# Edge slots trimmed to 49 chunks with a ragged last partition, and the log-sum-exp backward phase rescheduled with its aggregate add folded into the matmul group

A Trainium2 kernel in raw Bass, reviewed for correctness before it was run.

## The reference

~~~python
import numpy as np
import jax
import jax.numpy as jnp
def _softmax(x, axis=-1):
    return jax.nn.softmax(x, axis=axis)
def _gelu(x):
    return jax.nn.gelu(x, approximate=True)
def _silu(x):
    return jax.nn.silu(x)
def _sigmoid(x):
    return jax.nn.sigmoid(x)
def _layernorm(x, axis=-1, eps=1e-05):
    m = jnp.mean(x, axis=axis, keepdims=True)
    v = jnp.var(x, axis=axis, keepdims=True)
    return (x - m) / jnp.sqrt(v + eps)
def _scatter_add(tgt, idx, src, axis=0):
    return tgt.at[idx].add(src)
def _segment_sum(src, seg, n):
    return jax.ops.segment_sum(src, seg, n)
kernel_name = 'mk_gnn_resnorm_d4_gnn_r64_8f1290'
def setup_inputs(seed: int=0):
    np.random.seed(seed)
    _w = jnp.asarray
    def _rec_inputs():
        import jax
        import jax.numpy as jnp
        _gk = jax.random.key(seed)
        x = -0.000202 + 1 * jax.random.normal(jax.random.fold_in(_gk, 1), (100000, 128), jnp.float32)
        src = jax.random.randint(jax.random.fold_in(_gk, 2), (25000,), 0, 100000, jnp.int32)
        dst = jnp.minimum((100000 * jax.random.uniform(jax.random.fold_in(_gk, 3), (25000,)) ** 2.0).astype(jnp.int32), 99999)
        _o = jnp.argsort(dst, stable=True)
        src = src[_o]
        dst = dst[_o]
        return (x, src, dst)
    x, src, dst = _rec_inputs()
    def _L0_gnn_setup():
        import jax, jax.numpy as jnp
        import numpy as np
        N_NODES = 50000
        N_EDGES = 25000
        HIDDEN = 128
        HEADS = 8
        PER_HEAD = HIDDEN // HEADS
        NEG_SLOPE = 0.2
        key = jax.random.key(seed)
        ks = jax.random.split(key, 7)
        feat = jax.random.normal(ks[0], (N_NODES, HIDDEN), dtype=jnp.float32)
        src = jax.random.randint(ks[1], (N_EDGES,), 0, N_NODES, dtype=jnp.int32)
        dst = jax.random.randint(ks[2], (N_EDGES,), 0, N_NODES, dtype=jnp.int32)
        W = jax.random.normal(ks[3], (HIDDEN, HEADS * PER_HEAD), dtype=jnp.float32) / np.sqrt(HIDDEN)
        attn_l = jax.random.normal(ks[4], (HEADS, PER_HEAD), dtype=jnp.float32) / np.sqrt(PER_HEAD)
        attn_r = jax.random.normal(ks[5], (HEADS, PER_HEAD), dtype=jnp.float32) / np.sqrt(PER_HEAD)
        bias = jnp.zeros((HEADS * PER_HEAD,), dtype=jnp.float32)
        return {'feat': feat, 'src': src, 'dst': dst, 'W': W, 'attn_l': attn_l, 'attn_r': attn_r, 'bias': bias}
    _L0_gnn_all = _L0_gnn_setup()
    _L0_gnn_in = {k: v for k, v in _L0_gnn_all.items() if k in ('W', 'attn_l', 'attn_r', 'bias')}
    del _L0_gnn_all
    def _L1_gnn_setup():
        import jax, jax.numpy as jnp
        import numpy as np
        K = 4
        ROUTIT = 6
        EPS = 1e-12
        def l2norm(v):
            n = jnp.linalg.norm(v, axis=-1, keepdims=True)
            return v / jnp.maximum(n, EPS)
        key = jax.random.key(seed)
        k1, k2, k3, k4 = jax.random.split(key, 4)
        n, in_dim = (100000, 128)
        m = 25000
        d = K * 32
        x = jax.random.normal(k1, (n, in_dim), dtype=jnp.float32)
        src_trg = jax.random.randint(k2, (2, m), 0, n, dtype=jnp.int64)
        lim = 1.0 / np.sqrt(in_dim)
        W = jax.random.uniform(k3, (d, in_dim), minval=-lim, maxval=lim, dtype=jnp.float32)
        b = jax.random.uniform(k4, (d,), minval=-lim, maxval=lim, dtype=jnp.float32)
        return {'x': x, 'src_trg': src_trg, 'W': W, 'b': b}
    _L1_gnn_all = _L1_gnn_setup()
    _L1_gnn_in = {k: v for k, v in _L1_gnn_all.items() if k in ('W', 'b')}
    del _L1_gnn_all
    def _L2_gnn_setup():
        import jax, jax.numpy as jnp
        import numpy as np
        NUM_STEPS = 1
        def _seg_mean(vals, idx, num_nodes):
            s = jax.ops.segment_sum(vals, idx, num_segments=num_nodes)
            cnt = jax.ops.segment_sum(jnp.ones((vals.shape[0],), vals.dtype), idx, num_segments=num_nodes)
            return s / jnp.maximum(cnt, 1.0)[:, None]
        def _gru_cell(a, h, w_ih, w_hh, b_ih, b_hh):
            gi = a @ w_ih.T + b_ih
            gh = h @ w_hh.T + b_hh
            H = h.shape[1]
            i_r, i_z, i_n = (gi[:, :H], gi[:, H:2 * H], gi[:, 2 * H:])
            h_r, h_z, h_n = (gh[:, :H], gh[:, H:2 * H], gh[:, 2 * H:])
            r = jax.nn.sigmoid(i_r + h_r)
            z = jax.nn.sigmoid(i_z + h_z)
            n = jnp.tanh(i_n + r * h_n)
            return (1.0 - z) * n + z * h
        key = jax.random.key(seed)
        ks = jax.random.split(key, 8)
        N, E, H = (100000, 10000, 128)
        sc = 1.0 / np.sqrt(H)
        feat = jax.random.normal(ks[0], (N, H), jnp.float32)
        src = jax.random.randint(ks[1], (E,), 0, N, jnp.int32)
        dst = jax.random.randint(ks[2], (E,), 0, N, jnp.int32)
        W_in = jax.random.normal(ks[3], (H, H), jnp.float32) * sc
        W_out = jax.random.normal(ks[4], (H, H), jnp.float32) * sc
        w_ih = jax.random.normal(ks[5], (3 * H, 2 * H), jnp.float32) * sc
        w_hh = jax.random.normal(ks[6], (3 * H, H), jnp.float32) * sc
        return {'feat': feat, 'src': src, 'dst': dst, 'W_in': W_in, 'b_in': jnp.zeros((H,), jnp.float32), 'W_out': W_out, 'b_out': jnp.zeros((H,), jnp.float32), 'w_ih': w_ih, 'w_hh': w_hh, 'b_ih': jnp.zeros((3 * H,), jnp.float32), 'b_hh': jnp.zeros((3 * H,), jnp.float32)}
    _L2_gnn_all = _L2_gnn_setup()
    _L2_gnn_in = {k: v for k, v in _L2_gnn_all.items() if k in ('W_in', 'b_in', 'W_out', 'b_out', 'w_ih', 'w_hh', 'b_ih', 'b_hh')}
    del _L2_gnn_all
    def _L3_gnn_setup():
        import jax, jax.numpy as jnp
        import numpy as np
        TAU = 1.0
        EPS = 1e-30
        LN_EPS = 1e-05
        def _scatter_logsumexp(src, index, dim_size):
            scaled = src.astype(jnp.float32) / TAU
            mx = jax.ops.segment_max(scaled, index, num_segments=dim_size)
            exp_val = jnp.exp(scaled - mx[index])
            sum_exp = jax.ops.segment_sum(exp_val, index, num_segments=dim_size)
            out = TAU * (mx + jnp.log(jnp.maximum(sum_exp, EPS)))
            deg = jax.ops.segment_sum(jnp.ones_like(index, dtype=jnp.int32), index, num_segments=dim_size)
            return jnp.where((deg > 0)[:, None], out, 0.0)
        key = jax.random.key(seed)
        ks = jax.random.split(key, 5)
        N, E, D_in, D_out = (50000, 12500, 128, 128)
        x = jax.random.normal(ks[0], (N, D_in), dtype=jnp.float32)
        edge_src = jax.random.randint(ks[1], (E,), 0, N, dtype=jnp.int64)
        edge_dst = jax.random.randint(ks[2], (E,), 0, N, dtype=jnp.int64)
        W = jax.random.normal(ks[3], (2 * D_in, D_out), dtype=jnp.float32) * (1.0 / np.sqrt(2 * D_in))
        b = jnp.zeros((D_out,), dtype=jnp.float32)
        gamma = jnp.ones((D_out,), dtype=jnp.float32)
        beta = jnp.zeros((D_out,), dtype=jnp.float32)
        return {'x': x, 'edge_src': edge_src, 'edge_dst': edge_dst, 'W': W, 'b': b, 'gamma': gamma, 'beta': beta}
    _L3_gnn_all = _L3_gnn_setup()
    _L3_gnn_in = {k: v for k, v in _L3_gnn_all.items() if k in ('W', 'b', 'gamma', 'beta')}
    del _L3_gnn_all
    return {'x': x, 'src': src, 'dst': dst, 'L0_gnn_W': _L0_gnn_in['W'], 'L0_gnn_attn_l': _L0_gnn_in['attn_l'], 'L0_gnn_attn_r': _L0_gnn_in['attn_r'], 'L0_gnn_bias': _L0_gnn_in['bias'], 'L1_gnn_W': _L1_gnn_in['W'], 'L1_gnn_b': _L1_gnn_in['b'], 'L2_gnn_W_in': _L2_gnn_in['W_in'], 'L2_gnn_b_in': _L2_gnn_in['b_in'], 'L2_gnn_W_out': _L2_gnn_in['W_out'], 'L2_gnn_b_out': _L2_gnn_in['b_out'], 'L2_gnn_w_ih': _L2_gnn_in['w_ih'], 'L2_gnn_w_hh': _L2_gnn_in['w_hh'], 'L2_gnn_b_ih': _L2_gnn_in['b_ih'], 'L2_gnn_b_hh': _L2_gnn_in['b_hh'], 'L3_gnn_W': _L3_gnn_in['W'], 'L3_gnn_b': _L3_gnn_in['b'], 'L3_gnn_gamma': _L3_gnn_in['gamma'], 'L3_gnn_beta': _L3_gnn_in['beta']}
def reference(x, src, dst, L0_gnn_W, L0_gnn_attn_l, L0_gnn_attn_r, L0_gnn_bias, L1_gnn_W, L1_gnn_b, L2_gnn_W_in, L2_gnn_b_in, L2_gnn_W_out, L2_gnn_b_out, L2_gnn_w_ih, L2_gnn_w_hh, L2_gnn_b_ih, L2_gnn_b_hh, L3_gnn_W, L3_gnn_b, L3_gnn_gamma, L3_gnn_beta):
    import jax
    import jax.numpy as jnp
    def _L0_gnn_ref(feat, src, dst, W, attn_l, attn_r, bias):
        import jax, jax.numpy as jnp
        import numpy as np
        N_NODES = 50000
        N_EDGES = 25000
        HIDDEN = 128
        HEADS = 8
        PER_HEAD = HIDDEN // HEADS
        NEG_SLOPE = 0.2
        N = feat.shape[0]
        z = (feat @ W).reshape(N, HEADS, PER_HEAD)
        el = jnp.einsum('nhp,hp->nh', z, attn_l)
        er = jnp.einsum('nhp,hp->nh', z, attn_r)
        e = jax.nn.leaky_relu(el[src] + er[dst], negative_slope=NEG_SLOPE)
        emax = jax.ops.segment_max(e, dst, num_segments=N)
        emax = jnp.where(jnp.isfinite(emax), emax, 0.0)
        a = jnp.exp(e - emax[dst])
        denom = jax.ops.segment_sum(a, dst, num_segments=N)
        msg = z[src] * a[:, :, None]
        agg = jax.ops.segment_sum(msg, dst, num_segments=N)
        out = agg / jnp.maximum(denom, 1e-09)[:, :, None]
        out = out + bias.reshape(1, HEADS, PER_HEAD)
        return out.reshape(N, HEADS * PER_HEAD)
    def _L1_gnn_ref(x, src_trg, W, b):
        import jax, jax.numpy as jnp
        import numpy as np
        K = 4
        ROUTIT = 6
        EPS = 1e-12
        def l2norm(v):
            n = jnp.linalg.norm(v, axis=-1, keepdims=True)
            return v / jnp.maximum(n, EPS)
        n = x.shape[0]
        d = W.shape[0]
        dd = d // K
        src, trg = (src_trg[0], src_trg[1])
        h = x @ W.T + b
        h = l2norm(h.reshape(n, K, dd))
        z = h[src]
        c = h
        for _ in range(ROUTIT):
            p = jnp.sum(z * c[trg], axis=2)
            p = jax.nn.softmax(p, axis=1)
            ws = p[:, :, None] * z
            c = c.at[trg].add(ws)
            c = l2norm(c)
        return c.reshape(n, d)
    def _L2_gnn_ref(feat, src, dst, W_in, b_in, W_out, b_out, w_ih, w_hh, b_ih, b_hh):
        import jax, jax.numpy as jnp
        import numpy as np
        NUM_STEPS = 1
        def _seg_mean(vals, idx, num_nodes):
            s = jax.ops.segment_sum(vals, idx, num_segments=num_nodes)
            cnt = jax.ops.segment_sum(jnp.ones((vals.shape[0],), vals.dtype), idx, num_segments=num_nodes)
            return s / jnp.maximum(cnt, 1.0)[:, None]
        def _gru_cell(a, h, w_ih, w_hh, b_ih, b_hh):
            gi = a @ w_ih.T + b_ih
            gh = h @ w_hh.T + b_hh
            H = h.shape[1]
            i_r, i_z, i_n = (gi[:, :H], gi[:, H:2 * H], gi[:, 2 * H:])
            h_r, h_z, h_n = (gh[:, :H], gh[:, H:2 * H], gh[:, 2 * H:])
            r = jax.nn.sigmoid(i_r + h_r)
            z = jax.nn.sigmoid(i_z + h_z)
            n = jnp.tanh(i_n + r * h_n)
            return (1.0 - z) * n + z * h
        N = feat.shape[0]
        h = feat
        for _ in range(NUM_STEPS):
            feat_in = h @ W_in.T + b_in
            feat_out = h @ W_out.T + b_out
            a_in = _seg_mean(feat_in[src], dst, N)
            a_out = _seg_mean(feat_out[dst], src, N)
            a = jnp.concatenate((a_in, a_out), axis=1)
            h = _gru_cell(a, h, w_ih, w_hh, b_ih, b_hh)
        return h
    def _L3_gnn_ref(x, edge_src, edge_dst, W, b, gamma, beta):
        import jax, jax.numpy as jnp
        import numpy as np
        TAU = 1.0
        EPS = 1e-30
        LN_EPS = 1e-05
        def _scatter_logsumexp(src, index, dim_size):
            scaled = src.astype(jnp.float32) / TAU
            mx = jax.ops.segment_max(scaled, index, num_segments=dim_size)
            exp_val = jnp.exp(scaled - mx[index])
            sum_exp = jax.ops.segment_sum(exp_val, index, num_segments=dim_size)
            out = TAU * (mx + jnp.log(jnp.maximum(sum_exp, EPS)))
            deg = jax.ops.segment_sum(jnp.ones_like(index, dtype=jnp.int32), index, num_segments=dim_size)
            return jnp.where((deg > 0)[:, None], out, 0.0)
        N = x.shape[0]
        src_feat = x[edge_src]
        agg = _scatter_logsumexp(src_feat, edge_dst, N)
        h = jnp.concatenate([x, agg], axis=-1) @ W + b
        mean = jnp.mean(h, axis=-1, keepdims=True)
        var = jnp.var(h, axis=-1, keepdims=True)
        h = (h - mean) * jax.lax.rsqrt(var + LN_EPS) * gamma + beta
        return jax.nn.relu(h)
    edge_index = jnp.stack([src, dst])
    x = _layernorm(x + _L0_gnn_ref(x, src, dst, L0_gnn_W, L0_gnn_attn_l, L0_gnn_attn_r, L0_gnn_bias), axis=-1)
    x = _layernorm(x + _L1_gnn_ref(x, edge_index, L1_gnn_W, L1_gnn_b), axis=-1)
    x = _layernorm(x + _L2_gnn_ref(x, src, dst, L2_gnn_W_in, L2_gnn_b_in, L2_gnn_W_out, L2_gnn_b_out, L2_gnn_w_ih, L2_gnn_w_hh, L2_gnn_b_ih, L2_gnn_b_hh), axis=-1)
    x = _layernorm(x + _L3_gnn_ref(x, src, dst, L3_gnn_W, L3_gnn_b, L3_gnn_gamma, L3_gnn_beta), axis=-1)
    return x
_drawn_inputs = setup_inputs
def setup_inputs(seed=0):
    import zlib
    import numpy as np
    out = dict(_drawn_inputs(seed))
    spreads = {'L0_gnn_bias': (0.0, 0.1),
     'L2_gnn_b_in': (0.0, 0.662),
     'L2_gnn_b_out': (0.0, 0.616),
     'L2_gnn_b_ih': (0.0, 0.1),
     'L2_gnn_b_hh': (0.0, 0.395),
     'L3_gnn_b': (0.0, 0.1),
     'L3_gnn_gamma': (1.0, 0.2),
     'L3_gnn_beta': (0.0, 0.1)}
    factors = {'L0_gnn_attn_r': 3.581, 'L1_gnn_b': 3.192}
    for name, (base, spread) in spreads.items():
        noise = np.random.default_rng([zlib.crc32(name.encode()), seed]).standard_normal(out[name].shape)
        drawn = base * np.exp(spread * noise) if base else spread * noise
        out[name] = jnp.asarray(drawn.astype(out[name].dtype))
    for name, factor in factors.items():
        out[name] = (out[name] * factor).astype(out[name].dtype)
    return out
~~~

## The kernel before

This version passed the check below.

Parts that the change does not touch are left out, as marked.

~~~python
import numpy as np
from contextlib import ExitStack, contextmanager
import concourse.bass as bass
from concourse import mybir
F32 = mybir.dt.float32
BF16 = mybir.dt.bfloat16
I32 = mybir.dt.int32
ALU = mybir.AluOpType
ACT = mybir.ActivationFunctionType
AX = mybir.AxisListType.X
P = 128
D = 128
N = 100000
E = 25000
K = 4
CH = K * P
NCH = 2 * -(-E // (2 * CH))
SLOTS = NCH * CH
T = SLOTS // P
HEADS, PER_HEAD = 8, 16
GROUPS, PER_GROUP = 4, 32
ROUTINGS = 6
LN_EPS = 1e-5
OUTSIDE = 1 << 20
RADIX_BITS = (6, 6, 5)
NEG = -1e30
AW = D + 4
class Step:
    CREDIT = 4
    def __init__(self, sem):
        self.sem = sem
    def wait(self, eng, chunk, back=0):
        eng.wait_ge(self.sem, chunk + (self.CREDIT + 1 - back))
class Dma:
    def __init__(self, sems, each, primed):
# ... lines 36 to 44 left out
class Phase:
# ... lines 46 to 49 left out
    def sb(self, name, shape, dt=F32):
        return self.ctx.enter_context(self.nc.sbuf_tensor(f"{self.name}_{name}", shape, dt))
    def ps(self, name, shape, dt=F32):
        return self.ctx.enter_context(self.nc.psum_tensor(f"{self.name}_ps_{name}", shape, dt))
    def sem(self, name):
        s = self.nc.alloc_semaphore(f"{self.name}_{name}")
# ... lines 56 to 70 left out
                    eng.dma_start(self.primer[0][row], self.primer[1][row]).then_inc(s, 16)
                row += 1
        if who == "sp":
            for s in self.steps:
                eng.sem_inc(s.sem, Step.CREDIT)
    def close(self):
        self.ctx.close()
        self.nc.clear_and_free_semaphores(self.sems)
        self.nc.all_engine_barrier()
def chunks(eng, n=NCH):
    with eng.Fori(0, n // 2) as i:
        for u in range(2):
            yield 2 * i + u, i, u
def rank_and_scatter(nc, primer, name, shift, bits, load, table_out, iota_in, tri_in, ones_in, unsorted):
    B = 1 << bits
    SC = 10
    ph = Phase(nc, name, primer)
    pairs = ph.sb("pairs", [P, T, 2], I32)
    dig_i = ph.sb("dig_i", [P, T], I32)
    dig = ph.sb("dig", [P, T])
    onehot = ph.sb("onehot", [P, B, T], BF16)
    count = ph.sb("count", [P, B, T])
    iota = ph.sb("iota", [P, B])
    tri = ph.sb("tri", [P, P])
    ones = ph.sb("ones", [P, P])
    ends = ph.sb("ends", [P, B])
    before = ph.sb("before", [P, B])
    held = ph.sb("held", [P, B])
    cum = ph.sb("cum", [P, B])
    base = ph.sb("base", [P, B])
    rank = ph.sb("rank", [P, T])
# ... lines 102 to 111 left out
    with nc.Block() as block:
        @block.sync
        def _(sp):
            with sp.If(sp.value_load(unsorted[0:1, 0:1], min_val=0, max_val=SLOTS) > 0):
                ph.prime(sp, "sp")
                for dst, src in ((iota[:], iota_in[:, 0:B]), (tri[:], tri_in), (ones[:], ones_in)):
                    sp.dma_start(dst, src).then_inc(loaded, 16)
                n_loads[0] = 3 + load(sp, pairs, loaded)
        @block.vector
# ... lines 121 to 151 left out
        def _(pe):
            with pe.If(pe.value_load(unsorted[0:1, 0:1], min_val=0, max_val=SLOTS) > 0):
                pe.wait_ge(loaded, 48)
                pe.wait_ge(counted, 1)
                nc.tensor.matmul(ps_below[:], tri[:], held[:], start=True, stop=True)
                nc.tensor.matmul(ps_total[:], ones[:], held[:], start=True, stop=True).then_inc(summed, 1)
        @block.gpsimd
        def _(pool):
            with pool.If(pool.value_load(unsorted[0:1, 0:1], min_val=0, max_val=SLOTS) > 0):
                ph.prime(pool, "pool")
                pool.wait_ge(ranked, 1)
                for c, i, u in chunks(pool, T // SC):
                    scattered.wait_before(pool, i, u)
                    nc.gpsimd.tensor_copy(st_rank[:, u], rank_i[:, bass.ds(c * SC, SC)])
                    nc.gpsimd.tensor_copy(st_pair[:, u], pairs[:, bass.ds(c * SC, SC), :]).then_inc(staged, 1)
                    pool.wait_ge(staged, c + 1)
                    pool.sem_inc(passed, 1)
                    for k in range(SC):
                        nc.gpsimd.indirect_dma_start(
                            table_out, bass.IndirectOffsetOnAxis(ap=st_rank[:, u, k:k + 1], axis=0),
                            st_pair[:, u, k], None).then_inc(scattered.sems[u], 16)
                scattered.wait_all(pool, T // SC)
    ph.close()
def check_order(nc, primer, load, table, ones_in, unsorted):
# ... lines 176 to 183 left out
    with nc.Block() as block:
        @block.sync
        def _(sp):
            n_loads[0] = 1 + load(sp, pairs, loaded)
            sp.dma_start(ones[:], ones_in).then_inc(loaded, 16)
            sp.wait_ge(loaded, 16 * n_loads[0])
            sp.dma_start(flat, pairs[:]).then_inc(stored, 16)
            sp.wait_ge(stored, 16)
            sp.wait_ge(cleared, 1)
            sp.dma_start(after[0:P - 1], flat[1:P, 0]).then_inc(turned, 16)
        @block.vector
        def _(dve):
            v = nc.vector
            v.memset(after[:], N).then_inc(cleared, 1)
            dve.wait_ge(loaded, 16 * n_loads[0])
            v.tensor_copy(key[:, 0:T], pairs[:, :, 0]).then_inc(link_s, 1)
            dve.wait_ge(turned, 16)
            v.tensor_copy(key[:, T:T + 1], after[:, 0:1]).then_inc(link_s, 1)
            dve.wait_ge(link_s, 2)
            v.tensor_tensor(above[:], key[:, 0:T], key[:, 1:T + 1], ALU.is_gt).then_inc(link_s, 1)
            dve.wait_ge(link_s, 3)
            v.tensor_reduce(count[:], above[:], AX, ALU.add).then_inc(counted, 1)
            dve.wait_ge(totalled, 1)
            v.tensor_copy(unsorted[:], ps_total[:]).then_inc(link_s, 1)
            dve.wait_ge(link_s, 4)
        @block.tensor
        def _(pe):
            pe.wait_ge(loaded, 16 * n_loads[0])
            pe.wait_ge(counted, 1)
            nc.tensor.matmul(ps_total[:], ones[:], count[:], start=True, stop=True).then_inc(totalled, 1)
    ph.close()
def sort_edges(nc, primer, src, dst, tables, consts, unsorted):
    own = E // T
    def load_inputs(sp, pairs, loaded):
        sp.dma_start(pairs[own:P], consts["padding"][own:P]).then_inc(loaded, 16)
        with nc.allow_non_contiguous_dma(reason="interleaves the edge list once"):
            sp.dma_start(pairs[0:own, :, 0], dst.rearrange("(p t) -> p t", t=T)).then_inc(loaded, 16)
            sp.dma_start(pairs[0:own, :, 1], src.rearrange("(p t) -> p t", t=T)).then_inc(loaded, 16)
        return 3
    def load_table(table):
        def load(sp, pairs, loaded):
            sp.dma_start(pairs[:], table.rearrange("(p t) w -> p t w", t=T)).then_inc(loaded, 16)
            return 1
        return load
    loads = [load_inputs, load_table(tables[0]), load_table(tables[1])]
    outs = [tables[0], tables[1], tables[0]]
    check_order(nc, primer, loads[0], tables[0], consts["ones"], unsorted)
    shift = 0
    for n, bits in enumerate(RADIX_BITS):
        rank_and_scatter(nc, primer, f"sort{n}", shift, bits, loads[n], outs[n], consts["iota"], consts["tri"], consts["ones"],
                         unsorted)
        shift += bits
def slot_tables(nc, primer, table, masks, lists, src_row, idx, src_col):
    ph = Phase(nc, "slots", primer)
# ... lines 238 to 247 left out
    with nc.Block() as block:
        @block.sync
        def _(sp):
            sp.dma_start(pairs[:], flat).then_inc(loaded, 16)
            sp.wait_ge(cleared, 1)
            sp.dma_start(edge[1:P, 0], flat[0:P - 1, T - 1]).then_inc(loaded, 16)
# ... lines 254 to 295 left out
U = 4
# ... lines 297 to 316 left out
def wait_other(step, eng, chunk, ahead, n):
    if not isinstance(chunk, int):
        step.wait(eng, chunk, back=-ahead)
    elif chunk + ahead >= 0:
        step.wait(eng, min(chunk + ahead, n - 1))
def row_scale(nc, out, src, mv, rstd, k=K):
    for j in range(k):
        last = nc.vector.tensor_scalar(out[:, j], src[:, j], mv[:, j, 0:1], rstd[:, j:j + 1], ALU.subtract, ALU.mult)
    return last
def spread(row):
    return row[None, :].to_broadcast([P, row.shape[0]])
NG = -(-N // CH) // 2 * 2 + (-(-N // CH)) % 2 * 2
assert NG * CH >= N and (NG - 1) * CH < N
def group_rows(table, c):
    start = N - CH if isinstance(c, int) and c == NG - 1 else c * CH
    return table[bass.ds(start, CH)].rearrange("(p k) d -> p k d", k=K)
def row_stats(nc, src, stats, k=K):
    for j in range(k):
        last = nc.vector.bn_stats(stats[:, j], src[:, j])
# ... lines 336 to 340 left out
def dense_first(nc, primer, x, x1, x2, w1t, bias0, b1, ident, small, tables_to_clear):
    ph = Phase(nc, "d1", primer)
    W = ph.sb("w", [P, D]); B0 = ph.sb("b0", [P, D]); B1 = ph.sb("b1", [P, D]); I = ph.sb("i", [P, P])
# ... lines 344 to 359 left out
    DEPTH = STORE
    with nc.Block() as block:
# ... lines 362 to 411 left out
        def _(dve):
# ... lines 413 to 415 left out
            for tick in ticks(dve, NG, DEPTH, peeled=1):
# ... lines 417 to 438 left out
                for c, i, u in tick.at(NORM0):
                    s["biased"].wait(dve, c)
                    row_stats(nc, xb[:, u], st[:, u, 0]).then_inc(s["measured0"].sem, 1)
                for c, i, u in tick.at(HB):
                    s["h_made"].wait(dve, c)
                    s["h_normed"].wait(dve, c, back=U)
                    s["squared"].wait(dve, c, back=U)
                    v.tensor_tensor(h[:, u], ps_h[:, u % 2], B1[:, None, :].to_broadcast([P, K, D]), ALU.add).then_inc(s["h_biased"].sem, 1)
                for c, i, u in tick.at(NORM0):
                    s["measured0"].wait(dve, c)
                    dve.sem_inc(passed, 1)
                    row_moments(nc, st[:, u, 0], mv[:, u, 0]).then_inc(s["moved0"].sem, 1)
                for c, i, u in tick.at(RSTD1):
                    s["scaled1"].wait(dve, c)
                    s["x2_made"].wait(dve, c, back=U)
                    v.scalar_tensor_tensor(shift[:, u], mv[:, u, 1, :, 0], -1.0, rstd[:, u, 1], ALU.mult, ALU.mult).then_inc(s["shifted"].sem, 1)
        @block.scalar
        def _(act):
# ... lines 457 to 459 left out
            for tick in ticks(act, NG, DEPTH, peeled=1):
                for c, i, u in tick.at(SUM):
                    s["h_biased"].wait(act, c)
                    s["reduced"].wait(act, c, back=U)
                    a.activation(sq[:, u], h[:, u], ACT.Square).then_inc(s["squared"].sem, 1)
# ... lines 465 to 484 left out
                for c, i, u in tick.at(SCALE):
                    s["shifted"].wait(act, c)
                    stored2.wait_before(act, i, u)
                    for k in range(K):
                        last = a.activation(x2r[:, u, k], y[:, u, k], ACT.Identity, scale=rstd[:, u, 1, k:k + 1], bias=shift[:, u, k:k + 1])
                    last.then_inc(s["x2_made"].sem, 1)
                for c, i, u in tick.at(X1):
                    s["x1_turned"].wait(act, c)
                    s["h_made"].wait(act, c, back=U)
                    a.copy(x1t[:, u], ps_t[:, u % 2]).then_inc(s["x1t_made"].sem, 1)
        @block.tensor
        def _(pe):
            pe.wait_ge(consts, 80)
            for tick in ticks(pe, NG, DEPTH, peeled=1):
                for c, i, u in tick.at(HB):
                    s["x1t_made"].wait(pe, c)
                    s["h_biased"].wait(pe, c, back=2)
                    for k in range(K):
                        last = nc.tensor.matmul(ps_h[:, u % 2, k], x1t[:, u, k * P:(k + 1) * P], W[:], start=True, stop=True)
# ... lines 504 to 511 left out
SRC, DST, FIRST, LAST, SRC_OUT = range(5)
# ... lines 513 to 535 left out
def gat_forward(nc, primer, x, idx, masks, w0, wt0, al, ar, bo16, ident, zt, l0t, xd0):
    ph = Phase(nc, "g0", primer)
    W = ph.sb("w", [P, D]); WT = ph.sb("wt", [P, D]); B16 = ph.sb("b16", [P, P]); I = ph.sb("i", [P, P])
# ... lines 539 to 551 left out
    TURN, MAKE, COPY, SCAN, STORE = 2, 3, 4, 5, 6
    DEPTH = STORE
# ... lines 554 to 647 left out
def gat_backward(nc, primer, idx, masks, bias0, sel8, ident, small, zt, l0t, xd0, x1):
# ... lines 649 to 669 left out
    DEPTH = SCAT
# ... lines 671 to 800 left out
def route_start(nc, primer, x1, idx, w1t, b1, bo32, ident, small, zt, ct, x1d):
    ph = Phase(nc, "r0", primer)
    W = ph.sb("w", [P, D]); BO = ph.sb("bo", [P, P]); I = ph.sb("i", [P, P]); bcol = ph.sb("bcol", [P, 1]); sm = ph.sb("sm", [P, 4])
# ... lines 804 to 814 left out
    TURN, H, SQ, ROOT, NORM, STORE = 2, 3, 4, 5, 6, 7
    DEPTH = STORE
# ... lines 817 to 906 left out
def route(nc, primer, n, idx, masks, bo32, av32, ident, small, zt, ct, x1d, x2):
# ... lines 908 to 913 left out
    BO = ph.sb("bo", [P, P]); AV = ph.sb("av", [P, P]); I = ph.sb("i", [P, P]); sm = ph.sb("sm", [P, 4])
# ... lines 915 to 935 left out
    START, SPREAD, SQ, CLAMP, ROOT, CN = 1, 2, 3, 4, 5, 6
    LOAD, SHIFT, WS, SCAN = (5 if last else 4), 7, 8, 9
    Y, RSTD, X2, STORE = 7, 8, 9, 10
    SAVE = DEPTH = STORE
# ... lines 940 to 1130 left out
def edge_means(nc, primer, x2, idx, src_col, masks, src_row, a, ident, x2d, ain, aout):
    ph = Phase(nc, "m", primer)
    WI = ph.sb("wi", [P, D]); WO = ph.sb("wo", [P, D]); I = ph.sb("i", [P, P]); bi = ph.sb("bi", [P, 1]); BOU = ph.sb("bou", [P, D])
    TRI = ph.sb("tri", [P, P]); sm = ph.sb("sm", [P, 4]); one = ph.sb("one", [P, CH]); none = ph.sb("none", [P, 1])
# ... lines 1135 to 1152 left out
    TURN, CMP, F, FIN, LIST, SCAN, TOT, RUN, COPY, MEAN, ACC, SCAT = 2, 2, 3, 4, 4, 5, 5, 6, 6, 7, 7, 8
    DEPTH = SCAT
# ... lines 1155 to 1319 left out
def dense_second(nc, primer, x2, ain, aout, x3, out, a, ident, small):
    ph = Phase(nc, "d2", primer)
    WIH = ph.sb("wih", [P, 2, 3 * D]); WHH = ph.sb("whh", [P, 3 * D]); W3 = ph.sb("w3", [P, D]); I = ph.sb("i", [P, P])
# ... lines 1323 to 1340 left out
    DEPTH = STORE
    with nc.Block() as block:
# ... lines 1343 to 1371 left out
        def _(pool):
# ... lines 1373 to 1376 left out
            for tick in ticks(pool, NG, DEPTH, peeled=1):
                for c, i, u in tick.at(MIX):
                    s["tanhed"].wait(pool, c)
                    s["mixed"].wait(pool, c, back=U)
                    g.tensor_tensor(df[:, u], xt[:, u, 0], n_[:, u], ALU.subtract).then_inc(s["differed"].sem, 1)
                for c, i, u in tick.at(AVG):
                    s["counted"].wait(pool, c)
                    s["turned"].wait(pool, c, back=U)
                    g.tensor_tensor(aon[:, u], ao[:, u, :, 0:D], rc[:, u][:, :, None].to_broadcast([P, K, D]), ALU.mult).then_inc(s["averaged"].sem, 1)
                for c, i, u in tick.at(MIX):
                    s["differed"].wait(pool, c)
                    g.tensor_tensor(df[:, u], df[:, u], rz[:, u, 1], ALU.mult).then_inc(s["weighed"].sem, 1)
                    s["y_turned"].wait(pool, c, back=U)
                    g.tensor_tensor(y[:, u], xt[:, u, 0], n_[:, u], ALU.add).then_inc(s["summed"].sem, 1)
                    s["weighed"].wait(pool, c)
                    s["summed"].wait(pool, c)
                    g.tensor_tensor(y[:, u], y[:, u], df[:, u], ALU.add).then_inc(s["mixed"].sem, 1)
                for j, delay in enumerate((MEAN0, MEAN1, MEAN2)):
                    for c, i, u in tick.at(delay):
                        s[f"moved{j}"].wait(pool, c)
                        s[("x3_made", "activated", "out_made")[j]].wait(pool, c, back=U)
                        g.tensor_tensor(rstd[:, u, j], ve[:, u, j], half[:], ALU.pow).then_inc(s[f"scaled{j}"].sem, 1)
        @block.vector
        def _(dve):
            v = nc.vector
            dve.wait_ge(consts, 16 * 9)
            v.tensor_tensor(brz[:], bih[:, 0:2], bhh[:, 0:2], ALU.add).then_inc(biases, 1)
            def stats(c, u, j, src):
                row_stats(nc, src, st[:, u, j]).then_inc(s[f"measured{j}"].sem, 1)
            def moments(c, u, j):
                s[f"measured{j}"].wait(dve, c)
                dve.sem_inc(passed, 1)
                row_moments(nc, st[:, u, j], mv[:, u, j]).then_inc(s[f"meaned{j}"].sem, 1)
            def variance(c, u, j):
                s[f"meaned{j}"].wait(dve, c)
                v.tensor_scalar(ve[:, u, j], mv[:, u, j, :, 1], LN_EPS, None, ALU.add).then_inc(s[f"moved{j}"].sem, 1)
            for tick in ticks(dve, NG, DEPTH, peeled=1):
                for c, i, u in tick.at(TANH):
# ... lines 1415 to 1438 left out
                for c, i, u in tick.at(MEAN1):
                    s["h_made"].wait(dve, c)
                    s["centred"].wait(dve, c, back=U)
                    v.tensor_tensor(h[:, u], ps_h[:], B3[:, None, :].to_broadcast([P, K, D]), ALU.add).then_inc(s["h_biased"].sem, 1)
                for c, i, u in tick.at(MEAN0):
                    s["y_moved"].wait(dve, c)
                    stats(c, u, 0, yr[:, u])
                for c, i, u in tick.at(MEAN1):
                    s["h_biased"].wait(dve, c)
                    stats(c, u, 1, h[:, u])
                for c, i, u in tick.at(MEAN0):
# ... lines 1450 to 1468 left out
                for c, i, u in tick.at(COUNT):
                    loaded.wait(dve, i, u)
                    s["averaged"].wait(dve, c, back=U)
                    v.tensor_scalar(rc[:, u], ao[:, u, :, D], 1.0, None, ALU.max).then_inc(s["clamped"].sem, 1)
                for c, i, u in tick.at(MEAN2):
                    moments(c, u, 2)
                for c, i, u in tick.at(COUNT):
                    s["clamped"].wait(dve, c)
                    v.reciprocal(rc[:, u], rc[:, u]).then_inc(s["counted"].sem, 1)
                for c, i, u in tick.at(MEAN2):
                    variance(c, u, 2)
        @block.scalar
        def _(act):
# ... lines 1482 to 1485 left out
            for tick in ticks(act, NG, DEPTH, peeled=1):
# ... lines 1487 to 1490 left out
                for c, i, u in tick.at(TURN):
                    s["turned"].wait(act, c)
                    s["n_made"].wait(act, c, back=U)
                    s["mixed"].wait(act, c, back=U)
                    f.copy(xt[:, u], ps_x[:]).then_inc(s["moved"].sem, 1)
                for c, i, u in tick.at(GATE):
                    s["r_made"].wait(act, c)
# ... lines 1498 to 1506 left out
                for c, i, u in tick.at(X3):
                    s["x3_turned"].wait(act, c)
                    s["h_made"].wait(act, c, back=U)
                    f.copy(x3t[:, u], ps_x[:, 1]).then_inc(s["x3t_made"].sem, 1)
        @block.tensor
        def _(pe):
            t = nc.tensor
            pe.wait_ge(consts, 16 * 9)
            for tick in ticks(pe, NG, DEPTH, peeled=1):
                for c, i, u in tick.at(TURN):
                    loaded.wait(pe, i, u)
                    s["averaged"].wait(pe, c)
                    s["moved"].wait(pe, c, back=1)
                    wait_other(s["y_moved"], pe, c, TURN - Y - 1, NG)
                    wait_other(s["x3t_made"], pe, c, TURN - X3 - 1, NG)
# ... lines 1522 to 1525 left out
                for c, i, u in tick.at(GATE):
                    s["moved"].wait(pe, c)
                    for gate, (made, read) in enumerate((("r_made", "r_gate"), ("z_made", "z_gate"))):
                        cols = slice(gate * D, (gate + 1) * D)
                        s[read].wait(pe, c, back=1)
                        t.matmul(ps_g[:, gate], WHH[:, cols], xt[:, u, 0], start=True, stop=False)
                        t.matmul(ps_g[:, gate], WIH[:, 0, cols], xt[:, u, 1], start=False, stop=False)
                        t.matmul(ps_g[:, gate], WIH[:, 1, cols], xt[:, u, 2], start=False, stop=True).then_inc(s[made].sem, 1)
                for c, i, u in tick.at(Y):
                    s["mixed"].wait(pe, c)
                    wait_other(s["moved"], pe, c, Y - TURN, NG)
                    for k in range(K):
                        done = t.transpose(ps_x[:, 0, k * P:(k + 1) * P], y[:, u, k * P:(k + 1) * P], I[:])
                    done.then_inc(s["y_turned"].sem, 1)
                for c, i, u in tick.at(X3):
                    s["x3_made"].wait(pe, c)
                    wait_other(s["moved"], pe, c, X3 - TURN, NG)
                    for k in range(K):
                        done = t.transpose(ps_x[:, 1, k * P:(k + 1) * P], x3r[:, u, k], I[:])
                    done.then_inc(s["x3_turned"].sem, 1)
                for c, i, u in tick.at(GATE):
                    s["gate_n"].wait(pe, c, back=1)
                    t.matmul(ps_g[:, 3], WHH[:, 2 * D:], xt[:, u, 0], start=True, stop=True)
                    t.matmul(ps_g[:, 2], WIH[:, 0, 2 * D:], xt[:, u, 1], start=True, stop=False)
                    t.matmul(ps_g[:, 2], WIH[:, 1, 2 * D:], xt[:, u, 2], start=False, stop=True).then_inc(s["n_made"].sem, 1)
                for c, i, u in tick.at(X3):
                    s["x3t_made"].wait(pe, c)
                    s["h_biased"].wait(pe, c, back=1)
                    for k in range(K):
                        done = t.matmul(ps_h[:, k], x3t[:, u, k * P:(k + 1) * P], W3[:], start=True, stop=True)
                    done.then_inc(s["h_made"].sem, 1)
    ph.close()
def lse_forward(nc, primer, x3, idx, masks, ident, xm):
    ph = Phase(nc, "l0", primer)
    I = ph.sb("i", [P, P]); rows = ph.sb("rows", [P, U, K, D]); mk = ph.sb("mk", [P, U, 1, CH], BF16); o = ph.sb("o", [P, U, 2, CH])
# ... lines 1561 to 1568 left out
    TURN, SCAN, STORE = 2, 3, 4
    DEPTH = STORE
    with nc.Block() as block:
# ... lines 1572 to 1591 left out
        def _(dve):
# ... lines 1593 to 1595 left out
            for tick in ticks(dve, NCH, DEPTH):
                for c, i, u in tick.at(SCAN):
                    moved.wait(dve, c)
                    masked.wait(dve, i, u)
                    stored.wait_before(dve, i, u)
# ... lines 1601 to 1605 left out
        def _(act):
            for tick in ticks(act, NCH, DEPTH):
                for c, i, u in tick.at(TURN):
                    turned.wait(act, c)
                    stored.wait_before(act, i, u)
                    nc.scalar.copy(o[:, u, 0], ps_x[:, u % 2]).then_inc(moved.sem, 1)
        @block.tensor
        def _(pe):
            pe.wait_ge(consts, 16)
            for tick in ticks(pe, NCH, DEPTH):
                for c, i, u in tick.at(TURN):
                    gathered.wait(pe, i, u)
                    moved.wait(pe, c, back=2)
                    for k in range(K):
                        done = nc.tensor.transpose(ps_x[:, u % 2, k * P:(k + 1) * P], rows[:, u, k], I[:])
                    done.then_inc(turned.sem, 1)
    ph.close()
def lse_backward(nc, primer, x3, idx, masks, a, ident, small, xm, out):
    ph = Phase(nc, "l1", primer)
    W3 = ph.sb("w3", [P, 2, D]); I = ph.sb("i", [P, P]); sm = ph.sb("sm", [P, 4]); none = ph.sb("none", [P, 1])
    B3 = ph.sb("b3", [P, D]); GA = ph.sb("ga", [P, D]); BE = ph.sb("be", [P, D])
    xs = ph.sb("xs", [P, U, 2, CH]); mk = ph.sb("mk", [P, U, 2, CH], BF16); mk2 = ph.sb("mk2", [P, U, 1, CH], BF16)
    rows, own, h, hn, w_, o = (ph.sb(n, [P, U, K, D]) for n in "rows own h hn w o".split())
    t1, mx, ex, sums, cl, agg, xt = (ph.sb(n, [P, U, CH]) for n in "t1 mx ex sums cl agg xt".split())
    st = ph.sb("st", [P, U, 2, K, 6]); mv = ph.sb("mv", [P, U, 2, K, 2]); lnv = ph.sb("lnv", [P, U, 2, K]); rstd = ph.sb("rstd", [P, U, 2, K])
    ps_x = ph.ps("x", [P, 2, CH]); ps_h = ph.ps("h", [P, 2, K, D])
    rr = Rows(ph, nc, idx, "rows", 1, bufs=U)
    outs = Rows(ph, nc, idx, "outs", 1, bufs=U)
    consts, vinit, passed = (ph.sem(s) for s in ("consts", "vinit", "passed"))
    gathered = ph.dma("gathered", each=K, bufs=U)
    loaded = ph.dma("loaded", each=2, bufs=U)
    masked2 = ph.dma("masked2", bufs=U)
    scattered = ph.dma("scattered", each=K, primed_by="pool", bufs=U)
    names = ("started spread shifted exped scanned clamped logged agg_made turned moved kept h_made h_biased measured0 meaned0 "
             "v_logged0 scaled0 centred activated joined measured1 meaned1 v_logged1 scaled1 out_made").split()
    s = {n: ph.step(n) for n in names}
    back = lambda c: c * -1 + (NCH - 1)
    START, SPREAD, EXP, SCAN, GATHER, AGG, TURN, H, NORM0, RSTD0, NORM1, RSTD1, OUT, SCAT = 1, 2, 3, 4, 4, 5, 6, 7, 8, 9, 10, 11, 12, 13
    DEPTH = SCAT
    with nc.Block() as block:
        @block.sync
        def _(sp):
            ph.prime(sp, "sp")
            for p, q in ((W3[:], a["w3"].rearrange("j d e -> d j e")), (I[:], ident), (sm[:], small), (B3[:], spread(a["b3"])),
                         (GA[:], spread(a["gamma"])), (BE[:], spread(a["beta"]))):
                sp.dma_start(p, q).then_inc(consts, 16)
            for tick in ticks(sp, NCH, DEPTH):
                for c, i, u in tick.at(EXP):
                    s["scanned"].wait(sp, c, back=U)
                    sp.dma_start(mk2[:, u], mask_rows(masks, 1, 0, 1, back(c))).then_inc(masked2.sems[u], 16)
                for c, i, u in tick.at(0):
                    s["spread"].wait(sp, c, back=U)
                    s["exped"].wait(sp, c, back=U)
                    sp.dma_start(xs[:, u], xm[back(c)]).then_inc(loaded.sems[u], 16)
                    sp.dma_start(mk[:, u], mask_rows(masks, 1, 0, 2, back(c))).then_inc(loaded.sems[u], 16)
        @block.gpsimd
        def _(pool):
            g = nc.gpsimd
            ph.prime(pool, "pool")
            pool.wait_ge(consts, 96)
            for tick in ticks(pool, NCH, DEPTH):
                for c, i, u in tick.at(START):
                    loaded.wait(pool, i, u)
                    s["spread"].wait(pool, c, back=U)
                    g.tensor_tensor(t1[:, u], mk[:, u, 1], xs[:, u, 1], ALU.mult).then_inc(s["started"].sem, 1)
                for c, i, u in tick.at(SCAT):
                    s["out_made"].wait(pool, c)
                    scattered.wait_before(pool, i, u)
                    outs.stage(pool, back(c), c, u, (FIRST,))
                    outs.scatter(u, 0, o[:, u], out, scattered.sems[u])
                for c, i, u in tick.at(AGG):
                    s["logged"].wait(pool, c)
                    s["h_made"].wait(pool, c, back=U)
                    g.tensor_tensor(agg[:, u], cl[:, u], mx[:, u], ALU.add).then_inc(s["agg_made"].sem, 1)
                for c, i, u in tick.at(GATHER):
                    s["turned"].wait(pool, c, back=U)
                    s["kept"].wait(pool, c, back=U)
                    rr.stage(pool, back(c), c, u, (DST,))
                    rr.gather(u, 0, rows[:, u], x3, gathered.sems[u])
        @block.vector
        def _(dve):
            v = nc.vector
            v.memset(none[:], 0.0).then_inc(vinit, 1)
            dve.wait_ge(vinit, 1)
            dve.wait_ge(consts, 96)
            def moments(c, u, j):
                s[f"measured{j}"].wait(dve, c)
                dve.sem_inc(passed, 1)
                row_moments(nc, st[:, u, j], mv[:, u, j]).then_inc(s[f"meaned{j}"].sem, 1)
            for tick in ticks(dve, NCH, DEPTH):
# ... lines 1696 to 1705 left out
                for c, i, u in tick.at(NORM0):
                    s["h_made"].wait(dve, c)
                    s["centred"].wait(dve, c, back=U)
                    v.tensor_tensor(h[:, u], ps_h[:, u % 2], B3[:, None, :].to_broadcast([P, K, D]), ALU.add).then_inc(s["h_biased"].sem, 1)
                for c, i, u in tick.at(NORM1):
                    s["activated"].wait(dve, c)
                    s["kept"].wait(dve, c)
                    v.scalar_tensor_tensor(w_[:, u], w_[:, u], 0.0, own[:, u], ALU.max, ALU.add).then_inc(s["joined"].sem, 1)
                for c, i, u in tick.at(NORM0):
                    s["h_biased"].wait(dve, c)
                    row_stats(nc, h[:, u], st[:, u, 0]).then_inc(s["measured0"].sem, 1)
                for c, i, u in tick.at(NORM1):
                    s["joined"].wait(dve, c)
                    row_stats(nc, w_[:, u], st[:, u, 1]).then_inc(s["measured1"].sem, 1)
                for c, i, u in tick.at(NORM0):
                    moments(c, u, 0)
                for c, i, u in tick.at(SPREAD):
                    s["started"].wait(dve, c)
                    s["spread"].wait(dve, c, back=1)
                    s["shifted"].wait(dve, c, back=U)
                    s["agg_made"].wait(dve, c, back=U)
                    v.tensor_tensor_scan(out=mx[:, u, ::-1], data0=mk[:, u, 0, ::-1], data1=t1[:, u, ::-1],
                                         initial=none[:] if isinstance(c, int) and c == 0 else mx[:, (u - 1) % U, 0:1],
                                         op0=ALU.mult, op1=ALU.add).then_inc(s["spread"].sem, 1)
                for c, i, u in tick.at(NORM1):
                    moments(c, u, 1)
                for c, i, u in tick.at(NORM0):
                    s["meaned0"].wait(dve, c)
                    s["activated"].wait(dve, c, back=U)
                    for k in range(K):
                        done = v.scalar_tensor_tensor(hn[:, u, k], h[:, u, k], mv[:, u, 0, k, 0:1], GA[:], ALU.subtract, ALU.mult)
                    done.then_inc(s["centred"].sem, 1)
                for c, i, u in tick.at(SCAN):
                    s["exped"].wait(dve, c)
                    masked2.wait(dve, i, u)
                    s["scanned"].wait(dve, c, back=1)
                    s["clamped"].wait(dve, c, back=U)
                    v.tensor_tensor_scan(out=sums[:, u, ::-1], data0=mk2[:, u, 0, ::-1], data1=ex[:, u, ::-1],
                                         initial=none[:] if isinstance(c, int) and c == 0 else sums[:, (u - 1) % U, 0:1],
                                         op0=ALU.mult, op1=ALU.add).then_inc(s["scanned"].sem, 1)
                for c, i, u in tick.at(SPREAD):
                    s["spread"].wait(dve, c)
                    v.tensor_tensor(xs[:, u, 0], xs[:, u, 0], mx[:, u], ALU.subtract).then_inc(s["shifted"].sem, 1)
                for c, i, u in tick.at(SCAN):
                    s["scanned"].wait(dve, c)
                    s["agg_made"].wait(dve, c, back=U)
                    v.tensor_scalar(cl[:, u], sums[:, u], 1e-30, None, ALU.max).then_inc(s["clamped"].sem, 1)
        @block.scalar
        def _(act):
            f = nc.scalar
            f.preload_act_table_set("natural_log_exp_and_others")
            act.wait_ge(consts, 96)
            for tick in ticks(act, NCH, DEPTH):
                for j, delay in enumerate((RSTD0, RSTD1)):
                    for c, i, u in tick.at(delay):
                        s[f"meaned{j}"].wait(act, c)
                        f.activation(lnv[:, u, j], mv[:, u, j, :, 1], ACT.Ln, bias=sm[:, 0:1]).then_inc(s[f"v_logged{j}"].sem, 1)
                for j, delay in enumerate((RSTD0, RSTD1)):
                    for c, i, u in tick.at(delay):
                        s[f"v_logged{j}"].wait(act, c)
                        s[("activated", "out_made")[j]].wait(act, c, back=U)
                        f.activation(rstd[:, u, j], lnv[:, u, j], ACT.Exp, scale=-0.5).then_inc(s[f"scaled{j}"].sem, 1)
                for c, i, u in tick.at(AGG):
                    s["clamped"].wait(act, c)
                    f.activation(cl[:, u], cl[:, u], ACT.Ln).then_inc(s["logged"].sem, 1)
                for c, i, u in tick.at(H):
                    s["moved"].wait(act, c)
                    s["joined"].wait(act, c, back=U)
                    f.copy(own[:, u], rows[:, u]).then_inc(s["kept"].sem, 1)
                for c, i, u in tick.at(EXP):
                    s["shifted"].wait(act, c)
                    s["scanned"].wait(act, c, back=U)
                    f.activation(ex[:, u], xs[:, u, 0], ACT.Exp).then_inc(s["exped"].sem, 1)
                for c, i, u in tick.at(TURN):
                    s["turned"].wait(act, c)
                    s["h_made"].wait(act, c, back=U)
                    f.copy(xt[:, u], ps_x[:, u % 2]).then_inc(s["moved"].sem, 1)
        @block.tensor
        def _(pe):
            t = nc.tensor
            pe.wait_ge(consts, 96)
            for tick in ticks(pe, NCH, DEPTH):
                for c, i, u in tick.at(H):
                    s["moved"].wait(pe, c)
                    s["agg_made"].wait(pe, c)
                    s["h_biased"].wait(pe, c, back=2)
                    for k in range(K):
                        t.matmul(ps_h[:, u % 2, k], xt[:, u, k * P:(k + 1) * P], W3[:, 0], start=True, stop=False)
                        done = t.matmul(ps_h[:, u % 2, k], agg[:, u, k * P:(k + 1) * P], W3[:, 1], start=False, stop=True)
                    done.then_inc(s["h_made"].sem, 1)
                for c, i, u in tick.at(TURN):
                    gathered.wait(pe, i, u)
                    s["moved"].wait(pe, c, back=2)
                    for k in range(K):
                        done = t.transpose(ps_x[:, u % 2, k * P:(k + 1) * P], rows[:, u, k], I[:])
                    done.then_inc(s["turned"].sem, 1)
    ph.close()
def gnn(nc, a, out, keep="Internal", stop=99):
    def dram(name, shape, dt=F32, kind="Internal"):
        return nc.dram_tensor(name, shape, dt, kind=kind).ap()
    primer = (dram("primer_out", (32, 64)), a["primer"])
    sorted_edges = [dram("edges0", (SLOTS, 2), I32), dram("edges1", (SLOTS, 2), I32)]
    masks, lists, src_row = dram("masks", (2, 3, SLOTS), BF16), dram("lists", (5, SLOTS), I32), dram("src_row", (SLOTS,))
    x1, x2, x3 = (dram(n, (N, D), F32, keep) for n in ("x1", "x2", "x3"))
# ... lines 1810 to 1813 left out
    with nc.sbuf_tensor("idx", [P, 5, T], I32) as idx, nc.sbuf_tensor("src_col", [P, T], F32) as src_col:
        with nc.sbuf_tensor("unsorted", [P, 1], I32) as unsorted:
# ... lines 1816 to 1822 left out
        with nc.sbuf_tensor("ct", [P, NCH, CH], F32) as ct:
# ... lines 1824 to 1833 left out
def constants():
# ... lines 1835 to 1842 left out
    return {
        "primer": np.zeros((32, 64), f),
        "iota": np.tile(np.arange(64, dtype=f), (P, 1)),
        "tri": np.triu(np.ones((P, P), f), 1),
        "ones": np.ones((P, P), f),
        "padding": np.tile(np.array([N, 0], np.int32), (P, T, 1)),
# ... lines 1849 to 1869 left out
def kernel(**inputs):
# ... lines 1871 to 1874 left out
    aps = {k: nc.dram_tensor(f"in_{k}", v.shape, mybir.dt.from_np(v.dtype), kind="ExternalInput").ap()
           for k, v in arrays.items()}
    out = nc.dram_tensor("out", (N, D), F32, kind="ExternalOutput").ap()
# ... lines 1878 to 1881 left out
~~~

## The change

The edge list was padded to an even number of 512-slot chunks, so one of the 50 chunks held only padding. The count becomes 49, which makes 196 columns per partition; the loader fills the partly used last partition with separate transfers, and the sort scatters 14 columns at a time. In the log-sum-exp backward phase the sum of the maximum and the log is no longer formed on GpSimd. TensorE instead multiplies `mx` and `cl` by the same weight in one accumulation group, which removes a buffer, a semaphore and one pipeline stage.

~~~diff
--- before.py
+++ after.py
@@ -13,11 +13,12 @@
 N = 100000
 E = 25000
 K = 4
 CH = K * P
-NCH = 2 * -(-E // (2 * CH))
+NCH = -(-E // CH)
 SLOTS = NCH * CH
 T = SLOTS // P
+assert T % 28 == 0
 HEADS, PER_HEAD = 8, 16
 GROUPS, PER_GROUP = 4, 32
 ROUTINGS = 6
 LN_EPS = 1e-5
@@ -82,9 +83,9 @@
         for u in range(2):
             yield 2 * i + u, i, u
 def rank_and_scatter(nc, primer, name, shift, bits, load, table_out, iota_in, tri_in, ones_in, unsorted):
     B = 1 << bits
-    SC = 10
+    SC = T // 14
     ph = Phase(nc, name, primer)
     pairs = ph.sb("pairs", [P, T, 2], I32)
     dig_i = ph.sb("dig_i", [P, T], I32)
     dig = ph.sb("dig", [P, T])
@@ -212,15 +213,22 @@
             pe.wait_ge(counted, 1)
             nc.tensor.matmul(ps_total[:], ones[:], count[:], start=True, stop=True).then_inc(totalled, 1)
     ph.close()
 def sort_edges(nc, primer, src, dst, tables, consts, unsorted):
-    own = E // T
+    own, rest = divmod(E, T)
+    assert rest > 0
     def load_inputs(sp, pairs, loaded):
-        sp.dma_start(pairs[own:P], consts["padding"][own:P]).then_inc(loaded, 16)
+        sp.dma_start(pairs[own:own + 1, rest:T], consts["padding"][own:own + 1, rest:T]).then_inc(loaded, 16)
+        n = 1
+        if own + 1 < P:
+            sp.dma_start(pairs[own + 1:P], consts["padding"][own + 1:P]).then_inc(loaded, 16)
+            n += 1
         with nc.allow_non_contiguous_dma(reason="interleaves the edge list once"):
-            sp.dma_start(pairs[0:own, :, 0], dst.rearrange("(p t) -> p t", t=T)).then_inc(loaded, 16)
-            sp.dma_start(pairs[0:own, :, 1], src.rearrange("(p t) -> p t", t=T)).then_inc(loaded, 16)
-        return 3
+            for w, nodes in enumerate((dst, src)):
+                sp.dma_start(pairs[0:own, :, w], nodes[0:own * T].rearrange("(p t) -> p t", t=T)).then_inc(loaded, 16)
+                sp.dma_start(pairs[own:own + 1, 0:rest, w], nodes[own * T:E][None, :]).then_inc(loaded, 16)
+                n += 2
+        return n
     def load_table(table):
         def load(sp, pairs, loaded):
             sp.dma_start(pairs[:], table.rearrange("(p t) w -> p t w", t=T)).then_inc(loaded, 16)
             return 1
@@ -1625,9 +1633,9 @@
     W3 = ph.sb("w3", [P, 2, D]); I = ph.sb("i", [P, P]); sm = ph.sb("sm", [P, 4]); none = ph.sb("none", [P, 1])
     B3 = ph.sb("b3", [P, D]); GA = ph.sb("ga", [P, D]); BE = ph.sb("be", [P, D])
     xs = ph.sb("xs", [P, U, 2, CH]); mk = ph.sb("mk", [P, U, 2, CH], BF16); mk2 = ph.sb("mk2", [P, U, 1, CH], BF16)
     rows, own, h, hn, w_, o = (ph.sb(n, [P, U, K, D]) for n in "rows own h hn w o".split())
-    t1, mx, ex, sums, cl, agg, xt = (ph.sb(n, [P, U, CH]) for n in "t1 mx ex sums cl agg xt".split())
+    t1, mx, ex, sums, cl, xt = (ph.sb(n, [P, U, CH]) for n in "t1 mx ex sums cl xt".split())
     st = ph.sb("st", [P, U, 2, K, 6]); mv = ph.sb("mv", [P, U, 2, K, 2]); lnv = ph.sb("lnv", [P, U, 2, K]); rstd = ph.sb("rstd", [P, U, 2, K])
     ps_x = ph.ps("x", [P, 2, CH]); ps_h = ph.ps("h", [P, 2, K, D])
     rr = Rows(ph, nc, idx, "rows", 1, bufs=U)
     outs = Rows(ph, nc, idx, "outs", 1, bufs=U)
@@ -1635,13 +1643,13 @@
     gathered = ph.dma("gathered", each=K, bufs=U)
     loaded = ph.dma("loaded", each=2, bufs=U)
     masked2 = ph.dma("masked2", bufs=U)
     scattered = ph.dma("scattered", each=K, primed_by="pool", bufs=U)
-    names = ("started spread shifted exped scanned clamped logged agg_made turned moved kept h_made h_biased measured0 meaned0 "
+    names = ("started spread shifted exped scanned clamped logged turned moved kept h_made h_biased measured0 meaned0 "
              "v_logged0 scaled0 centred activated joined measured1 meaned1 v_logged1 scaled1 out_made").split()
     s = {n: ph.step(n) for n in names}
     back = lambda c: c * -1 + (NCH - 1)
-    START, SPREAD, EXP, SCAN, GATHER, AGG, TURN, H, NORM0, RSTD0, NORM1, RSTD1, OUT, SCAT = 1, 2, 3, 4, 4, 5, 6, 7, 8, 9, 10, 11, 12, 13
+    START, SPREAD, EXP, GATHER, SCAN, LOG, TURN, H, NORM0, RSTD0, NORM1, RSTD1, OUT, SCAT = 1, 2, 3, 3, 4, 5, 5, 6, 7, 8, 9, 10, 11, 12
     DEPTH = SCAT
     with nc.Block() as block:
         @block.sync
         def _(sp):
@@ -1672,12 +1680,8 @@
                     s["out_made"].wait(pool, c)
                     scattered.wait_before(pool, i, u)
                     outs.stage(pool, back(c), c, u, (FIRST,))
                     outs.scatter(u, 0, o[:, u], out, scattered.sems[u])
-                for c, i, u in tick.at(AGG):
-                    s["logged"].wait(pool, c)
-                    s["h_made"].wait(pool, c, back=U)
-                    g.tensor_tensor(agg[:, u], cl[:, u], mx[:, u], ALU.add).then_inc(s["agg_made"].sem, 1)
                 for c, i, u in tick.at(GATHER):
                     s["turned"].wait(pool, c, back=U)
                     s["kept"].wait(pool, c, back=U)
                     rr.stage(pool, back(c), c, u, (DST,))
@@ -1722,9 +1726,9 @@
                 for c, i, u in tick.at(SPREAD):
                     s["started"].wait(dve, c)
                     s["spread"].wait(dve, c, back=1)
                     s["shifted"].wait(dve, c, back=U)
-                    s["agg_made"].wait(dve, c, back=U)
+                    s["h_made"].wait(dve, c, back=U)
                     v.tensor_tensor_scan(out=mx[:, u, ::-1], data0=mk[:, u, 0, ::-1], data1=t1[:, u, ::-1],
                                          initial=none[:] if isinstance(c, int) and c == 0 else mx[:, (u - 1) % U, 0:1],
                                          op0=ALU.mult, op1=ALU.add).then_inc(s["spread"].sem, 1)
                 for c, i, u in tick.at(NORM1):
@@ -1747,9 +1751,9 @@
                     s["spread"].wait(dve, c)
                     v.tensor_tensor(xs[:, u, 0], xs[:, u, 0], mx[:, u], ALU.subtract).then_inc(s["shifted"].sem, 1)
                 for c, i, u in tick.at(SCAN):
                     s["scanned"].wait(dve, c)
-                    s["agg_made"].wait(dve, c, back=U)
+                    s["h_made"].wait(dve, c, back=U)
                     v.tensor_scalar(cl[:, u], sums[:, u], 1e-30, None, ALU.max).then_inc(s["clamped"].sem, 1)
         @block.scalar
         def _(act):
             f = nc.scalar
@@ -1764,9 +1768,9 @@
                     for c, i, u in tick.at(delay):
                         s[f"v_logged{j}"].wait(act, c)
                         s[("activated", "out_made")[j]].wait(act, c, back=U)
                         f.activation(rstd[:, u, j], lnv[:, u, j], ACT.Exp, scale=-0.5).then_inc(s[f"scaled{j}"].sem, 1)
-                for c, i, u in tick.at(AGG):
+                for c, i, u in tick.at(LOG):
                     s["clamped"].wait(act, c)
                     f.activation(cl[:, u], cl[:, u], ACT.Ln).then_inc(s["logged"].sem, 1)
                 for c, i, u in tick.at(H):
                     s["moved"].wait(act, c)
@@ -1786,13 +1790,14 @@
             pe.wait_ge(consts, 96)
             for tick in ticks(pe, NCH, DEPTH):
                 for c, i, u in tick.at(H):
                     s["moved"].wait(pe, c)
-                    s["agg_made"].wait(pe, c)
+                    s["logged"].wait(pe, c)
                     s["h_biased"].wait(pe, c, back=2)
                     for k in range(K):
                         t.matmul(ps_h[:, u % 2, k], xt[:, u, k * P:(k + 1) * P], W3[:, 0], start=True, stop=False)
-                        done = t.matmul(ps_h[:, u % 2, k], agg[:, u, k * P:(k + 1) * P], W3[:, 1], start=False, stop=True)
+                        t.matmul(ps_h[:, u % 2, k], mx[:, u, k * P:(k + 1) * P], W3[:, 1], start=False, stop=False)
+                        done = t.matmul(ps_h[:, u % 2, k], cl[:, u, k * P:(k + 1) * P], W3[:, 1], start=False, stop=True)
                     done.then_inc(s["h_made"].sem, 1)
                 for c, i, u in tick.at(TURN):
                     gathered.wait(pe, i, u)
                     s["moved"].wait(pe, c, back=2)
~~~

## The check

The check is the build for the chip, then a run in the instruction-level simulator with its race detector on. The run must end, and the outputs must be finite and agree with the reference within bounds. The ways it can end:

A. it passes
B. a data race: two accesses to the same memory (SBUF, PSUM or DRAM) that nothing orders, a PSUM bank conflict among them
C. a semaphore race: a wait that different increments can meet, or an increment or clear that is not ordered with a wait and can change what the wait sees
D. deadlock or hang: instructions wait on each other for ever, whether the build finds the cycle, the simulator stops, or the run times out
E. NaN or inf turns up in an output or on the way
F. wrong values: finite, but they differ from the reference by more than the check allows
G. a read of memory that was never written or still holds another tile's data, or an access out of bounds
H. the build refuses the kernel: no space, an operand or instruction that the hardware rules do not allow, or a check of the builder such as low-precision accumulation
I. the chip stops the program with an error

## The review, before the run

**Sizes.** `NCH = -(-E // CH)` gives 49, `SLOTS` 25088 and `T` 196. `T % 28 == 0` holds, `SC = T // 14` is 14 and `T // SC` is 14. That is even, so `chunks(pool, T // SC)` covers every column in seven trips. The buffers with a dimension `T` or `NCH` shrink.

**Ragged load.** `divmod(25000, 196)` is (127, 108).
- Padding fills partition 127, columns 108 to 195. The second padding DMA is skipped because `own + 1` equals `P`.
- Each of dst and src then brings 127 × 196 = 24892 elements plus 108. All regions are disjoint and `pairs` is fully written.
- Five DMAs are issued and `n` returns 5. `check_order` waits for 16·6 and the first sort pass counts 3+5; both take the number from `n_loads[0]`.
- `pe.wait_ge(loaded, 48)` does not identify its three DMAs by itself, but that line is old.
- With 127 partitions the interleaving DMA may use a single engine. Its 24892 short runs stay below the 65,535-descriptor limit in the Trainium skill's DMA page.

**Odd chunk count.** 50 was already no multiple of `U = 4`, so `ticks` had to handle a tail of two; 49 leaves one. `u % 2` still alternates with the chunk. Chunk 48 holds the same 424 real and 88 padding slots as before; only the all-padding chunk is gone. Backward phases used to begin on that chunk, so padding in a fresh buffer has already been exercised. The default `n=NCH` in `chunks` would drop a chunk now, but every visible chunk phase uses `ticks`.

**`mx`.** The DVE scan writes it; DVE and now PE read it.
- Read side: PE waits `logged`, which follows `clamped`. DVE issues that after its own `spread` wait, so the chain is complete.
- Reuse: `SPREAD` waits `s["h_made"].wait(dve, c, back=U)`, which is sem ≥ c+1, meaning four credits plus chunk c−4.

**`cl`.** DVE clamps, ACT takes Ln in place, PE reads after `logged`. The clamp of c waits `h_made` of c−4, which covers both the PE read and the earlier Ln.

**Deadlock.** The tight place is `SPREAD` (2) against `H` (6). At tick T, DVE waits for PE's `H` of chunk T−6, which runs in the same tick.
- That `H` needs `moved` and `logged` (ACT, stage 5, tick T−1) and `h_biased` of T−8 (DVE, stage 7, tick T−1). PE issues `H` before `TURN`. Nothing points back into DVE's tick T.
- The clamp's `h_made` lies two ticks back.
- `GATHER` at 3 needs `kept` of T−7 (ACT, tick T−1) and `turned` of T−7 (tick T−2).
- ACT `LOG` needs `clamped` from T−1. ACT `TURN` needs PE's `TURN` in the same tick, and PE needs only earlier ACT ticks.
- From `GATHER` and `TURN` on, every stage moved by one together, so relative reuse distances are unchanged.

**PSUM.** `ps_h[:, u % 2]` is one 2 KiB bank holding four consecutive groups. Each group is start, middle, stop, and finishes before the next start clears the bank's bits. `h_biased` with `back=2` protects the bank.

**Other reuse.** `xt` waits `h_made`, `rows` waits `turned` and `kept`, `t1` waits `spread`, and `sums` waits `clamped`. No visible use of `agg`, `agg_made` or `AGG` remains, and the stage tuple unpacks 14 names from 14 values.

**Numerics.** mx·W + cl·W equals (mx+cl)·W up to fp32 rounding. The clamp at 1e-30 still guards Ln.

**Least trust.** The omitted helpers deserve it: the tail of `ticks`, `wait_all`, and any omitted code that relies on an even `NCH`. The old value of 50 with four buffers makes generic handling very likely.

A 0.87, B 0.03, C 0.01, D 0.03, E 0.01, F 0.02, G 0.01, H 0.02, I 0.00.

Forecast: A.

## The result

The version passed the check.

## Which parts matter

Each of these was run through the same check:

- the change without its part at lines 216 to 1629 (from `own = E // T`) of the kernel before: was refused by the build ("ValueError: Cannot solve for p in group ["p", "t"]. input_dims = [["p", "t"]], input_shape = [25000], assignments = {"t": 196} /   line 231, in sort_edges: check_order(nc, primer, loads[0], tables[0], consts["ones"], unsorted) /   line 186, in check_order: @block.sync")

## Why

The change has two halves. One run bears on the first. The second is supported by the code and by the pass of the whole.

**Edge layout.** With 50 chunks, `T` was 200 and 25000 edges filled exactly 125 partitions. With 49, `T` is 196 and `divmod(E, T)` gives 127 full partitions and 108 edges left over.

The run without the new loader, whose left-out range also reaches the line that names the `agg` buffer, decides that the loader is needed. The build stops in `check_order` with "Cannot solve for p in group ["p", "t"]", `input_shape = [25000]`, `{"t": 196}`. The new code reshapes only `nodes[0:own * T]`, which is 24892 elements and divides evenly. It sends the last 108 by `nodes[own * T:E][None, :]`.

The regions are disjoint: columns 0 to 107 of partition 127 get edges, and columns 108 to 195 get padding. Together with partitions 0 to 126 they fill `pairs`.

The count follows the transfers. There are one padding and four edge transfers, and `return n` gives 5. `check_order` then waits for 6 × 16. Had the old `return 3` stayed, that wait would have asked for 4 × 16, which could be met with transfers still in flight (not run).

**Scatter.** `SC = T // 14` makes 14 trips of 14 columns, and `chunks` runs them in pairs. The old `SC = 10` would give 19 trips, of which `n // 2` pairs cover 18, so a sort pass that runs would scatter 180 of the 196 columns (not run).

**`mx` and `cl` read by TensorE.** GpSimd no longer forms the sum, so TensorE became the last reader of both buffers.
- For a read, `s["logged"].wait(pe, c)` is enough. ScalarE raises `logged` after waiting for `clamped`, and VectorE raises `clamped` after the clamp. By then VectorE has already waited for `spread` of the same chunk.
- For a reuse, both the scan into `mx` and the clamp into `cl` now carry `s["h_made"].wait(dve, c, back=U)`. With four credits this means that the matmuls of chunk c−4 are done.
- The neighbouring `shifted` wait covers only VectorE's own subtraction. Dropping the `h_made` wait would let the scan overwrite `mx` under TensorE (not run).

**The schedule.** `SPREAD` of chunk T−2 now waits for `H` of chunk T−6, which falls in the same tick T, because `H` is 6.
- That `H` needs `moved` and `logged` of chunk T−6, both from ScalarE's tick T−1.
- It also needs `h_biased` of chunk T−8 from VectorE's tick T−1.
- In the printed code nothing leads back to VectorE's tick T, so this wait closes no cycle.

**PSUM.** Each `ps_h[:, u % 2]` fills one bank with four column groups. For each k the three matmuls run as start, middle and stop before the next k starts. The Trainium skill's PSUM page says that a first matmul clears the accumulate bits of the whole bank in the quadrants it writes. Looping over all k once per operand would therefore have let later starts make earlier groups overwrite their partial sums (not run). The same weight `W3[:, 1]` for `mx` and `cl` gives the old product of the sum, up to rounding.

**Not settled.** No run separates the chunk count from the log-sum-exp change, and none tests the single waits. How the omitted phases handle 49 chunks is shown only by the pass of the whole. `setup_inputs` already sorts the edges by `dst`, and the scatter loop runs only if `unsorted` is above zero, so by the printed code the pass does not exercise the new `SC`.

## On a chip

By the engine-count rule on the Trainium skill's DMA page, the interleaving loads now span 127 partitions and would run on one engine, where 125 partitions would have used five. About 24,892 short runs per load stay under that page's limit of 65,535 descriptors per engine, but nothing shown measures their time or the gain from the shorter pipeline.

## The review in hindsight

The forecast of A was right. The deciding step was the deadlock trace: "At tick T, DVE waits for PE's `H` of chunk T−6, which runs in the same tick." The review found the reuse wait that the new schedule moved into the same tick. It then followed each input of that `H` back to tick T−1 or earlier instead of trusting the stage list.

The loader was closed with real numbers as well: 127 and 108, 24892 plus 108, five transfers against the returned count. The one run with a part left out concerns this loader and confirms that 25000 does not divide by 196.

There is a small gap. For `mx` the review names VectorE and TensorE as readers but does not mention the carry `mx[:, (u - 1) % U, 0:1]`, which the next chunk's scan reads. It is ordered by `s["spread"].wait(dve, c, back=1)`, so the conclusion stands.

## What to carry to other kernels

When a padded size is trimmed, redo every division that depended on it. Here 25000 was a multiple of 200 but not of 196, and the build refused the old reshape. When an intermediate sum is folded into a matmul group, TensorE becomes a reader of the operands, so whatever overwrites them must also be ordered after its matmuls, directly or through other waits, and the order after any other reader must stay. Keep each accumulation group closed before the next one starts in the same bank, since a start clears that bank's accumulate bits in the quadrants it writes.
